# A change to a kernel

A Trainium2 kernel in Tile for eight cores. Each change is traced through the code before it is run; then its result is given, and at the end why.

## The inputs

From the reference program:

~~~python
kernel_name = 'mk_recurrent_d1_jaxref_r4_5c5fb3'
~~~

The reference program's inputs, by name, type and shape, before any split over the cores:

~~~text
L0_attn_x: bfloat16 [32, 512, 256]
L0_attn_x_proj_w: bfloat16 [64, 256]
L0_attn_dt_proj_w: bfloat16 [256, 32]
L0_attn_dt_proj_b: bfloat16 [256]
L0_attn_A_log: bfloat16 [256, 16]
L0_attn_D: bfloat16 [256]
L0_attn_x_proj_b_w: bfloat16 [64, 256]
L0_attn_dt_proj_b_w: bfloat16 [256, 32]
L0_attn_dt_proj_b_b: bfloat16 [256]
L0_attn_A_b_log: bfloat16 [256, 16]
L0_attn_D_b: bfloat16 [256]
L0_ffn_Wp1: bfloat16 [256, 128]
L0_ffn_bp1: bfloat16 [128]
L0_ffn_Wp2: bfloat16 [128, 8]
L0_ffn_bp2: bfloat16 [8]
L0_ffn_W1: bfloat16 [8, 256, 512]
L0_ffn_b1: bfloat16 [8, 512]
L0_ffn_W2: bfloat16 [8, 512, 256]
L0_ffn_b2: bfloat16 [8, 256]
L0_ffn_Wo: bfloat16 [256, 256]
L0_ffn_bo: bfloat16 [256]
~~~

## The kernel

This version passes the check below.

~~~python
import concourse.bass as bass
import concourse.tile as tile
from concourse import mybir
from concourse.kernels.custom_comms.mesh import tile_mesh_allgather_device
F32 = mybir.dt.float32
BF = mybir.dt.bfloat16
ACTF = mybir.ActivationFunctionType
ALU = mybir.AluOpType
ET = mybir.EngineType
NB, L, DI, NS, R = 4, 512, 256, 16, 32
P = "L0_attn_"
Q = "L0_ffn_"
LA = 11
SK = 4
def input_shard_spec():
    return {"L0_attn_x": (("core_a", "core_b", "hbm"), None, None)}
def is_b(b, k, s):
    if b == 0 and k == 0 and s < 2:
        return False
    if b == NB - 1 and k == 1 and s >= NS - SK:
        return False
    return s % 4 != 0
def kernel(tc, ins, outs):
    nc = tc.nc
    x_in, out = ins[P + "x"], outs[0]
    V, S, G, T, SY = nc.vector, nc.scalar, nc.gpsimd, nc.tensor, nc.sync
    from contextlib import ExitStack
    with ExitStack() as st:
        cst = st.enter_context(tc.sbuf_pool(name="cst", bufs=1))
        wk = st.enter_context(tc.sbuf_pool(name="wk", bufs=2))
        hp = st.enter_context(tc.sbuf_pool(name="hp", bufs=5))
        dgp = st.enter_context(tc.sbuf_pool(name="dgp", bufs=4))
        drp = st.enter_context(tc.tile_pool(name="drp", bufs=1, space=bass.MemoryType.DRAM))
        bxp = st.enter_context(tc.psum_pool(name="bxp", bufs=2))
        yp = st.enter_context(tc.psum_pool(name="yp", bufs=1))
        mp = st.enter_context(tc.psum_pool(name="mp", bufs=2))
        st.enter_context(tc.manual_schedule(engines={ET.PE, ET.Activation, ET.DVE, ET.Pool}))
        def ps(shape, dt=F32):
            return mp.tile(shape, dt, name="m", tag="m")
        xs = [cst.tile([128, 4, DI], BF, name="x%d" % b) for b in range(NB)]
        def ldx(b):
            SY.dma_start(out=xs[b][:], in_=x_in[b, :, :].rearrange("(j p) d -> p j d", p=128))
        xl = cst.tile([4, DI], BF, name="xl")
        pw = cst.tile([64, 2, DI], BF, name="pw")
        dtw = cst.tile([128, 2, 2, R], BF, name="dtw")
        al = cst.tile([128, 2, 2, NS], BF, name="al")
        dsm = cst.tile([128, 2, 2, 2], BF, name="dsm")
        wp1 = cst.tile([128, 2, 128], BF, name="wp1")
        wp2 = cst.tile([128, 8], BF, name="wp2")
        bp1 = cst.tile([128, 1], BF, name="bp1")
        bp2 = cst.tile([1, 8], BF, name="bp2")
        wo = cst.tile([128, 2, DI], BF, name="wo")
        bo = cst.tile([1, DI], BF, name="bo")
        ldx(0)
        S.dma_start(out=xl[:], in_=x_in[:, L - 1, :])
        names = (("dt_proj_w", "A_log", "D", "dt_proj_b"), ("dt_proj_b_w", "A_b_log", "D_b", "dt_proj_b_b"))
        G.dma_start(out=pw[:, 0, :], in_=ins[P + "x_proj_w"][:, :])
        S.dma_start(out=dtw[:, :, 0, :], in_=ins[P + names[0][0]][:, :].rearrange("(h p) r -> p h r", p=128))
        G.dma_start(out=pw[:, 1, :], in_=ins[P + "x_proj_b_w"][:, :])
        S.dma_start(out=dtw[:, :, 1, :], in_=ins[P + names[1][0]][:, :].rearrange("(h p) r -> p h r", p=128))
        S.dma_start(out=wp1[:], in_=ins[Q + "Wp1"][:, :].rearrange("(h p) d -> p h d", p=128))
        SY.dma_start(out=bp1[:], in_=ins[Q + "bp1"][:].unsqueeze(1))
        for k, (a, b_, c, d_) in enumerate(names):
            SY.dma_start(out=dsm[:, 1, k, :], in_=ins[P + d_][:].rearrange("(h p) -> p h", p=128))
        for k, (a, b_, c, d_) in enumerate(names):
            SY.dma_start(out=al[:, :, k, :], in_=ins[P + b_][:, :].rearrange("(h p) r -> p h r", p=128))
        SY.dma_start(out=wp2[:], in_=ins[Q + "Wp2"][:, :])
        SY.dma_start(out=bp2[:], in_=ins[Q + "bp2"][:].unsqueeze(0))
        for k, (a, b_, c, d_) in enumerate(names):
            SY.dma_start(out=dsm[:, 0, k, :], in_=ins[P + c][:].rearrange("(h p) -> p h", p=128))
        for b in range(1, NB):
            ldx(b)
        SY.dma_start(out=wo[:], in_=ins[Q + "Wo"][:, :].rearrange("(h p) d -> p h d", p=128))
        SY.dma_start(out=bo[:], in_=ins[Q + "bo"][:].unsqueeze(0))
        zt = wk.tile([128, 4, 512], BF, name="h1", bufs=1)
        G.memset(zt[:], 0.0)
        img = [drp.tile([16, 65536], BF, name="img%d" % k) for k in range(2)]
        for k in (1, 0):
            for q in range(4):
                SY.dma_start(out=img[k][q * 4:q * 4 + 4, :].rearrange("c (p f) -> p c f", p=128), in_=zt[:])
        ones = cst.tile([128, 128], BF, name="ones")
        ident = cst.tile([128, 128], BF, name="ident")
        identf = cst.tile([4, 4], F32, name="identf")
        mhalf = cst.tile([128, 4], F32, name="mhalf")
        mvx = cst.tile([128, NB + 1, 4, 2], F32, name="mvx")
        rsx = cst.tile([128, NB + 1, 4], F32, name="rsx")
        pre = cst.tile([128, 1], F32, name="pre")
        V.memset(ones[:], 1.0)
        V.memset(mhalf[:], -0.5)
        V.memset(mvx[:], 1.0)
        S.activation(pre[:], mhalf[:, 0:1], ACTF.Gelu)
        G.affine_select(out=ident[:], in_=ones[:], pattern=[[1, 128]], compare_op=ALU.is_equal, fill=0.0, base=0, channel_multiplier=-1)
        G.tensor_copy(identf[:], ident[:4, :4])
        at = [cst.tile([128, 1025], BF, name="a%d" % i) for i in range(LA)]
        for t in at:
            G.memset(t[:, 0:1025:512], 0.0)
        def stats(b, js):
            bs = [wk.tile([128, 6], F32, name="bs", bufs=6) for _ in js]
            for q, j in zip(bs, js):
                V.bn_stats(q[:], xs[b][:, j, :])
            for q, j in zip(bs, js):
                V.bn_aggr(mvx[:, b, j, :], q[:])
        def rstd(b, n=4):
            v = wk.tile([128, 4], F32, name="ve")
            V.tensor_scalar(v[:, 0:n], mvx[:, b, 0:n, 1], 1e-5, None, ALU.add)
            G.tensor_tensor(rsx[:, b, 0:n], v[:, 0:n], mhalf[:, 0:n], ALU.pow)
        xn = {}
        def norm(b, j):
            if j == 0:
                xn[b] = wk.tile([128, 4, DI], BF, name="xn", tag="t2", bufs=3)
            V.tensor_scalar(xn[b][:, j, :], xs[b][:, j, :], mvx[:, b, j, 0:1], rsx[:, b, j:j + 1], ALU.subtract, ALU.mult)
        xnT = [cst.tile([128, 2, 512], BF, name="xnT%d" % b) for b in range(NB)]
        def tpose_pe(b):
            m = ps([128, 2, 4, 128], BF)
            for j in range(4):
                for h in range(2):
                    T.transpose(m[:, h, j, :], xn[b][:, j, h * 128:h * 128 + 128], ident[:])
            return m[:].rearrange("p h j t -> p h (j t)")
        Wd = [[cst.tile([128, 2, DI], BF, name="Wd%d%d" % (k, q)) for q in range(2)] for k in range(2)]
        pbT = cst.tile([128, 2, 64], BF, name="pbT")
        BC = [cst.tile([128, 4, 64], BF, name="BC%d" % b) for b in range(NB)]
        de = [[cst.tile([128, 2, 512], F32, name="de%d%d" % (b, k)) for k in range(2)] for b in range(NB)]
        uT = [[cst.tile([128, 4, DI], BF, name="uT%d%d" % (b, k)) for k in range(2)] for b in range(NB)]
        CTd = [drp.tile([32, 512], BF, name="CTd%d" % b) for b in range(NB)]
        dsf = cst.tile([128, 2, 2, 2], F32, name="dsf")
        gt = [cst.tile([128, 4, DI], BF, name="gt%d" % b) for b in range(NB)]
        def bc_pe(b):
            m = ps([128, 4, 64])
            for j in range(4):
                for h in range(2):
                    T.matmul(m[:, j, :], xnT[b][:, h, j * 128:j * 128 + 128], pbT[:, h, :], start=(h == 0), stop=(h == 1))
            return m
        def sp_pe(b, k, h):
            m = ps([128, 512])
            sp_mm(m[:], b, k, h)
            return m
        def sp_mm(o, b, k, h):
            for q in range(2):
                for hi in range(2):
                    T.matmul(o, Wd[k][q][:, hi, h * 128:h * 128 + 128], xnT[b][:, hi, :], start=(q == 0 and hi == 0), stop=(q == 1 and hi == 1))
        def sp_act(m, b, k, h):
            S.activation(de[b][k][:, h, :], m[:], ACTF.Softplus, bias=dsf[:, 1, k, h:h + 1])
        def utr_pe(u):
            m = ps([128, 2, 4, 128], BF)
            for h in range(2):
                for j in range(4):
                    T.transpose(m[:, h, j, :], u[:, h, j * 128:j * 128 + 128], ident[:])
            return m
        def ut_out(b, k):
            return uT[b][k][:].rearrange("p j (h d) -> p h j d", h=2)
        def ct_pe(b):
            m = ps([32, 512])
            for h in range(2):
                T.matmul(m[:], pbT[:, h, 32:64], xnT[b][:, h, :], start=(h == 0), stop=(h == 1))
            return m
        def ct_act(m, b, eng=None):
            ct = wk.tile([32, 512], BF, name="ct")
            if eng is None:
                S.activation(ct[:], m[:], ACTF.Copy)
            else:
                eng.tensor_copy(ct[:], m[:])
            SY.dma_start(out=CTd[b][:], in_=ct[:])
        def warm(n):
            m = ps([128, 4, 128])
            for j in range(n):
                T.matmul(m[:], ones[:], ones[:].unsqueeze(1).to_broadcast([128, 4, 128]), start=(j == 0), stop=(j == n - 1))
        LR = NB
        bsl = wk.tile([128, 6], F32, name="bs", bufs=6)
        V.bn_stats(bsl[:4], xl[:])
        V.bn_aggr(mvx[:4, LR, 0, :], bsl[:4])
        rstd(LR, 1)
        bs0 = [wk.tile([128, 6], F32, name="bs", bufs=6) for _ in range(4)]
        V.bn_stats(bs0[0][:], xs[0][:, 0, :])
        V.bn_stats(bs0[1][:], xs[0][:, 1, :])
        xln = cst.tile([4, DI], F32, name="xln")
        V.tensor_scalar(xln[:], xl[:], mvx[:4, LR, 0, 0:1], rsx[:4, LR, 0:1], ALU.subtract, ALU.mult)
        V.bn_stats(bs0[2][:], xs[0][:, 2, :])
        V.bn_stats(bs0[3][:], xs[0][:, 3, :])
        for j in range(4):
            V.bn_aggr(mvx[:, 0, j, :], bs0[j][:])
        rstd(0)
        def preload(fn):
            S.activation(pre[:], mhalf[:, 0:1], fn)
        warm(9)
        mp_ = ps([128, 2, 2, 32], BF)
        for h in range(2):
            for k in range(2):
                T.transpose(mp_[:, h, k, :], pw[32:64, k, h * 128:h * 128 + 128], ident[32:64, 32:64], tile_position=(32, 0))
        m = ps([32, 2, 2, 128], BF)
        for k in range(2):
            for h in range(2):
                T.transpose(m[:, k, h, :], dtw[:, h, k, :], ident[:])
        dtwT = cst.tile([32, 2, DI], BF, name="dtwT")
        S.activation(dtwT[:].rearrange("p k (h d) -> p k h d", h=2), m[:], ACTF.Copy)
        for h in range(2):
            S.activation(pbT[:].rearrange("p h (q k s) -> p h k q s", q=2, k=2)[:, h], mp_[:, h].rearrange("p k (q s) -> p k q s", q=2), ACTF.Copy)
        m = ps([128, 2, 4])
        for h in range(2):
            T.transpose(m[:, h, :], xln[:, h * 128:h * 128 + 128], identf[:])
        xlT = cst.tile([128, 2, 4], F32, name="xlT")
        V.tensor_copy(xlT[:], m[:])
        mw = bxp.tile([128, 2, 512], F32, name="bx")
        for k in range(2):
            for hi in range(2):
                T.matmul(mw[:, k, hi * DI:hi * DI + DI], pw[0:32, k, hi * 128:hi * 128 + 128], dtwT[:, k, :], start=(hi == 0), stop=(hi == 1))
        wp1f = cst.tile([128, 2, 128], F32, name="wp1f")
        bp1f = cst.tile([128, 1], F32, name="bp1f")
        S.activation(wp1f[:], wp1[:], ACTF.Copy)
        S.activation(bp1f[:], bp1[:], ACTF.Copy)
        for k in range(2):
            S.activation(Wd[k][0][:].rearrange("p a d -> p (a d)"), mw[:, k, :], ACTF.Copy)
        m = ps([128, 4])
        for h in range(2):
            T.matmul(m[:], wp1f[:, h, :], xlT[:, h, :], start=(h == 0), stop=(h == 1))
        gl = cst.tile([128, 4], F32, name="gl")
        S.activation(gl[:], m[:], ACTF.Gelu, bias=bp1f[:, 0:1])
        preload(ACTF.Softplus)
        G.tensor_copy(dsf[:, 1], dsm[:, 1])
        for j in range(4):
            norm(0, j)
        V.tensor_tensor(Wd[0][1][:].rearrange("p a d -> p (a d)"), mw[:, 0, :], Wd[0][0][:].rearrange("p a d -> p (a d)"), ALU.subtract)
        warm(5)
        mt = tpose_pe(0)
        S.activation(xnT[0][:, 0, :], mt[:, 0, :], ACTF.Copy)
        V.tensor_copy(xnT[0][:, 1, :], mt[:, 1, :])
        V.tensor_tensor(Wd[1][1][:].rearrange("p a d -> p (a d)"), mw[:, 1, :], Wd[1][0][:].rearrange("p a d -> p (a d)"), ALU.subtract)
        warm(2)
        u = wk.tile([128, 2, 512], BF, name="u", tag="t2", bufs=3)
        for k in range(2):
            for h in range(2):
                if k == 0:
                    m = bxp.tile([128, 2, 512], F32, name="bx")[:, 0, :]
                else:
                    m = ps([128, 512])[:]
                sp_mm(m, 0, k, h)
                if k == 0 and h == 0:
                    mb = bc_pe(0)
                    V.tensor_copy(BC[0][:], mb[:])
                S.activation(de[0][k][:, h, :], m, ACTF.Softplus, bias=dsf[:, 1, k, h:h + 1])
                if k == 0:
                    V.tensor_tensor(u[:, h], de[0][0][:, h, :], xnT[0][:, h, :], ALU.mult)
        aneg = cst.tile([128, 2, 2, NS], F32, name="aneg")
        S.activation(aneg[:], al[:], ACTF.Exp)
        mu = utr_pe(u)
        for h in range(2):
            V.tensor_copy(ut_out(0, 0)[:, h], mu[:, h])
        V.tensor_scalar(aneg[:], aneg[:], -1.0, None, ALU.mult)
        ct_act(ct_pe(0), 0, V)
        rt = {"W": {}}
        def consts():
            wp2f = cst.tile([128, 8], F32, name="wp2f")
            V.tensor_copy(wp2f[:], wp2[:])
            bp2f = cst.tile([1, 8], F32, name="bp2f")
            V.tensor_copy(bp2f[:], bp2[:])
            m = ps([1, 4, 8])
            for b in range(NB):
                T.matmul(m[:, b, :], gl[:, b:b + 1], wp2f[:], start=True, stop=True)
            V.tensor_copy(dsf[:, 0], dsm[:, 0])
            dsum = cst.tile([128, 2], F32, name="dsum")
            V.tensor_tensor(dsum[:], dsf[:, 0, 0, :], dsf[:, 0, 1, :], ALU.add)
            diagd = cst.tile([128, 2, 128], BF, name="diagd")
            for h in range(2):
                V.tensor_scalar(diagd[:, h, :], ident[:], dsum[:, h:h + 1], None, ALU.mult)
            rt["diagd"] = diagd
            yield "S"
            lg = cst.tile([1, 4, 8], F32, name="lg")
            V.tensor_tensor(lg[:], m[:], bp2f[:].unsqueeze(1).to_broadcast([1, 4, 8]), ALU.add)
            mx = cst.tile([1, 4, 8], F32, name="mx")
            ix = cst.tile([1, 4, 8], mybir.dt.uint32, name="ix")
            for b in range(NB):
                V.max_with_indices(mx[:, b, :], ix[:, b, :], lg[:, b, :])
            rt["ix"] = ix
            bos = cst.tile([1, DI], BF, name="bos")
            V.tensor_scalar(bos[:], bo[:], 0.3, None, ALU.mult)
            rt["bos"] = bos
            yield "S"
        def wload(b):
            e = nc.sync.value_load(rt["ix"][0:1, b, 0:1], min_val=0, max_val=7)
            w1 = wk.tile([128, 2, 512], BF, name="w1")
            w2 = wk.tile([128, 4, DI], BF, name="w2")
            b1 = cst.tile([128, 4], BF, name="b1_%d" % b)
            b2 = cst.tile([128, 2], BF, name="b2_%d" % b)
            SY.dma_start(out=w1[:], in_=ins[Q + "W1"][bass.ds(e, 1), :, :].rearrange("e (h p) f -> p (e h) f", p=128))
            SY.dma_start(out=w2[:], in_=ins[Q + "W2"][bass.ds(e, 1), :, :].rearrange("e (h p) f -> p (e h) f", p=128))
            SY.dma_start(out=b1[:], in_=ins[Q + "b1"][bass.ds(e, 1), :].rearrange("e (h p) -> p (e h)", p=128))
            SY.dma_start(out=b2[:], in_=ins[Q + "b2"][bass.ds(e, 1), :].rearrange("e (h p) -> p (e h)", p=128))
            b1f = cst.tile([128, 4], F32, name="b1f_%d" % b)
            b2f = cst.tile([128, 2], F32, name="b2f_%d" % b)
            rt["W"][b] = (w1, w2, b1f, b2f, b1, b2)
        hold = [False]
        ready = {("de", 0), ("BC", 0)}
        ffn_up = {}
        pending = []
        def pipe(items):
            for q, (pe, post) in enumerate(items):
                c = pe()
                pending.append(lambda c=c, post=post: post(c))
                yield "S" if q == len(items) - 1 else None
        def ut_items(b, k):
            u = wk.tile([128, 2, 512], BF, name="u", tag="t2", bufs=3)
            G.tensor_tensor(u[:], de[b][k][:], xnT[b][:], ALU.mult)
            return (lambda: utr_pe(u), lambda m: S.activation(ut_out(b, k), m[:], ACTF.Copy))
        def late_u(b, k):
            it = ut_items(b, k)
            yield "S"
            yield "S"
            yield from pipe([it])
        def prep(b):
            stats(b, (0, 1))
            yield "S"
            stats(b, (2, 3))
            yield "S"
            rstd(b)
            yield "S"
            yield "S"
            nmr = wk.tile([128, 4], F32, name="nmr")
            V.scalar_tensor_tensor(nmr[:], mvx[:, b, :, 0], -1.0, rsx[:, b, :], ALU.mult, ALU.mult)
            xn[b] = wk.tile([128, 4, DI], BF, name="xn", tag="t2", bufs=3)
            for j in range(4):
                pending.append(lambda j=j: S.activation(xn[b][:, j, :], xs[b][:, j, :], ACTF.Identity, scale=rsx[:, b, j:j + 1], bias=nmr[:, j:j + 1]))
                if j % 2:
                    yield "S"
            yield from tpc(b)
            ready.add(("BC", b))
        def sp_items(b):
            return [(lambda k=k, h=h: sp_pe(b, k, h), lambda m, k=k, h=h: sp_act(m, b, k, h)) for k in range(2) for h in range(2)]
        def background():
            yield from consts()
            wload(0)
            ready.add(("BC", 0))
            yield from late_u(0, 1)
            for b in range(NB):
                if b < NB - 1:
                    wload(b + 1)
                    yield from prep(b + 1)
                f = ffn(b)
                if b < NB - 1:
                    yield from held(b, sp_items(b + 1), 6 if b else 5)
                    ready.add(("de", b + 1))
                    yield from late_u(b + 1, 0)
                f.send(None)
                yield from held(b, ffn_up[b], 6 if b else 5)
                yield from f
                if b < NB - 1:
                    yield from late_u(b + 1, 1)
        def held(b, items, ahead):
            while ep[0] < min(cur[0] + ahead, 32 * b + 32):
                yield "S"
            print('HOLD', b, cur[0], ep[0])
            hold[0] = True
            debt[0] += 1.28
            yield from pipe(items)
            hold[0] = False
            debt[0] += 1.28
            yield "S"
            print('REL', b, cur[0], ep[0])
        def tpc(b):
            def post(m):
                S.activation(xnT[b][:], m, ACTF.Copy)
            def bcpost(m):
                S.activation(BC[b][:], m[:], ACTF.Copy)
            yield from pipe([(lambda: tpose_pe(b), post)])
            yield from pipe([(lambda: bc_pe(b), bcpost), (lambda: ct_pe(b), lambda m: ct_act(m, b))])
        def ffn(b):
            w1, w2, b1f, b2f, b1, b2 = rt["W"][b]
            G.tensor_copy(b1f[:], b1[:])
            G.tensor_scalar(b2f[:], b2[:], 0.3, 1.0, ALU.mult, ALU.mult)
            h1 = wk.tile([128, 4, 512], BF, name="h1", bufs=1)
            rr = wk.tile([128, 2, 512], BF, name="rr")
            def up(f):
                m = ps([128, 512])
                for h in range(2):
                    T.matmul(m[:], w1[:, h, f * 128:f * 128 + 128], xnT[b][:, h, :], start=(h == 0), stop=(h == 1))
                return m
            def down(q):
                m = ps([128, 512])
                for f in range(4):
                    T.matmul(m[:], w2[:, f, q * 128:q * 128 + 128], h1[:, f, :], start=(f == 0), stop=(f == 3))
                return m
            def gate_pe(i):
                m = ps([128, 2, DI])
                for jj in range(2):
                    j = i * 2 + jj
                    for q in range(2):
                        T.matmul(m[:, jj, :], rr[:, q, j * 128:j * 128 + 128], wo[:, q, :], start=(jj == 0 and q == 0), stop=False)
                    T.matmul(m[:, jj, :], ones[0:1, :], rt["bos"][:], start=False, stop=False)
                    for h in range(2):
                        T.matmul(m[:, jj, h * 128:h * 128 + 128], xnT[b][:, h, j * 128:j * 128 + 128], ident[:], start=False, stop=(jj == 1 and h == 1))
                return m
            tz = {}
            def gate_act(m, i):
                mm = m[:].rearrange("p a d -> p (a d)")
                th = wk.tile([128, 512], BF, name="th", tag="t1", bufs=5)
                S.activation(th[:], mm, ACTF.Tanh, scale=0.5)
                tz[i] = (th, mm)
            def gate_mul(i):
                th, mm = tz[i]
                go = gt[b][:, i * 2:i * 2 + 2, :].rearrange("p a d -> p (a d)")
                V.scalar_tensor_tensor(go, th[:], 1.0, mm, ALU.add, ALU.mult)
            ffn_up[b] = [(lambda f=f: up(f), lambda m, f=f: S.activation(h1[:, f, :], m[:], ACTF.Gelu, bias=b1f[:, f:f + 1])) for f in range(4)]
            yield "S"
            yield from pipe([(lambda q=q: down(q), lambda m, q=q: S.activation(rr[:, q, :], m[:], ACTF.Identity, scale=0.3, bias=b2f[:, q:q + 1])) for q in range(2)])
            yield "S"
            for i in range(2):
                yield from pipe([(lambda i=i: gate_pe(i), lambda m, i=i: gate_act(m, i))])
                yield "S"
                yield "S"
                gate_mul(i)
            ready.add(("gt", b))
            print("GT", b, cur[0], ep[0])
        units = [(b, k, s) for b in range(NB) for k in range(2) for s in range(NS)]
        n = len(units)
        bx_t, h_t, hT_t, pr_t, dgB, dgC, cbt, ys = {}, {}, {}, {}, {}, {}, {}, {}
        ep, cur = [0], [0]
        def exp():
            i = ep[0]
            b, k, s = units[i]
            o = 0 if k else 1
            for h in range(2):
                S.activation(at[i % LA][:, h * 512 + 1:h * 512 + 512], de[b][k][:, h, o:o + 511], ACTF.Exp, scale=aneg[:, h, k, s:s + 1])
            ep[0] += 1
        debt = [0.0]
        def pump(i, lim):
            while ep[0] < n and ep[0] < i + LA and ("de", units[ep[0]][0]) in ready:
                if ep[0] > i + 2 and (hold[0] or debt[0] + 1.22 > lim):
                    break
                exp()
                debt[0] += 1.22
        def diag(b, c, d):
            G.affine_select(out=d, in_=BC[b][:, :, c:c + 1].to_broadcast([128, 4, 128]), pattern=[[0, 4], [1, 128]], compare_op=ALU.is_equal, fill=0.0, base=0, channel_multiplier=-1)
        def scatter(b, k):
            assert ("BC", b) in ready
            for j in range(4):
                t = img[k][:]
                dst = bass.AP(tensor=t.tensor, offset=t.offset + j * 128, ap=[[513, 128], [65536, 16]])
                SY.dma_start(out=dst, in_=BC[b][:, j, k * 16:k * 16 + 16])
        def mkB(i):
            if i >= n or i in dgB:
                return
            b, k, s = units[i]
            d = dgp.tile([128, 2, 4, 128], BF, name="dgB", bufs=6)
            if b == 0 and k == 0:
                for q in range(2):
                    diag(b, k * 16 + s + q, d[:, q])
            else:
                SY.dma_start(out=d[:].rearrange("p q j t -> p q (j t)"), in_=img[k][s:s + 2, :].rearrange("q (p f) -> p q f", p=128))
            dgB[i], dgB[i + 1] = d[:, 0], d[:, 1]
        def mkC(i):
            if i < n and not is_b(*units[i]) and i not in dgC:
                b, k, s = units[i]
                dgC[i] = dgp.tile([128, 4, 128], BF, name="dgC", bufs=SK)
                diag(b, 32 + k * 16 + s, dgC[i][:])
        def loadC(i):
            if i >= n or not is_b(*units[i]):
                return
            b, k, s = units[i]
            q = s // 4
            if (b, k, q) not in cbt:
                t = dgp.tile([128, 3, 512], BF, name="cb", bufs=3)
                r0 = k * 16 + 4 * q + 1
                SY.dma_start(out=t[:], in_=CTd[b][r0:r0 + 3, :].unsqueeze(0).to_broadcast([128, 3, 512]))
                cbt[b, k, q] = t
        def bx(i):
            if i >= n:
                return
            b, k, s = units[i]
            m = bxp.tile([128, 2, 512], F32, name="bx")
            bx_t[i] = m
            for h in range(2):
                for j in range(4):
                    T.matmul(m[:, h, j * 128:j * 128 + 128], uT[b][k][:, j, h * 128:h * 128 + 128], dgB[i][:, j, :], start=True, stop=True)
        def scan(i):
            b, k, s = units[i]
            h_t[i] = hp.tile([128, 1024], BF, name="h")
            x = bx_t[i][:].rearrange("p h t -> p (h t)")
            if k:
                V.tensor_tensor_scan(h_t[i][:][:, ::-1], at[i % LA][:, 1:1025][:, ::-1], x[:, ::-1], 0.0, ALU.mult, ALU.add)
            else:
                V.tensor_tensor_scan(h_t[i][:], at[i % LA][:, 0:1024], x, 0.0, ALU.mult, ALU.add)
        def tr(i):
            if is_b(*units[i]):
                return
            hT_t[i] = ps([128, 8, 128], BF)
            for j in range(8):
                T.transpose(hT_t[i][:, j, :], h_t[i][:, j * 128:j * 128 + 128], ident[:])
        def post_b(i):
            b, k, s = units[i]
            if is_b(b, k, s):
                p = hp.tile([128, 2, 512], BF, name="pr", bufs=3)
                c = cbt[b, k, s // 4][:, s % 4 - 1, :]
                G.tensor_tensor(p[:], h_t[i][:].rearrange("p (h t) -> p h t", h=2), c.unsqueeze(1).to_broadcast([128, 2, 512]), ALU.mult)
                pr_t[i] = p
        def post_a(i):
            if not is_b(*units[i]):
                t = hp.tile([128, 2, 4, 128], BF, name="hT", bufs=3)
                S.activation(t[:].rearrange("p h j d -> p (h j) d"), hT_t[i][:], ACTF.Copy)
                hT_t[i] = t
                debt[0] += 0.9
        def yinit(b):
            for q in range(2):
                ys[b, q] = yp.tile([128, 2, DI], F32, name="y%d" % q)
                for jj in range(2):
                    for h in range(2):
                        t0 = (q * 2 + jj) * 128
                        T.matmul(ys[b, q][:, jj, h * 128:h * 128 + 128], xnT[b][:, h, t0:t0 + 128], rt["diagd"][:, h, :], start=(jj == 0 and h == 0), stop=False)
        left = {b: n // NB for b in range(NB)}
        def cm(i):
            b, k, s = units[i]
            if left[b] == n // NB:
                yinit(b)
            left[b] -= 1
            for j in range(4):
                y = ys[b, j // 2][:, j % 2, :]
                stop = (left[b] == 0 and j % 2 == 1)
                if is_b(b, k, s):
                    for h in range(2):
                        T.matmul(y[:, h * 128:h * 128 + 128], pr_t[i][:, h, j * 128:j * 128 + 128], ident[:], start=False, stop=stop and h == 1)
                else:
                    T.matmul(y.rearrange("p (h d) -> p h d", h=2), dgC[i][:, j, :], hT_t[i][:, :, j, :], start=False, stop=stop)
        def final(b, q, eng):
            tmp = wk.tile([128, 512], F32, name="tmp")
            V.scalar_tensor_tensor(tmp[:], ys[b, q][:].rearrange("p a d -> p (a d)"), 0.5, gt[b][:, q * 2:q * 2 + 2, :].rearrange("p a d -> p (a d)"), ALU.mult, ALU.mult)
            og = wk.tile([128, 512], BF, name="og", tag="t1", bufs=5)
            eng.tensor_tensor(og[:], tmp[:], xs[b][:, q * 2:q * 2 + 2, :].rearrange("p a d -> p (a d)"), ALU.add)
            return og
        evs = {}
        def gather(b, q, og):
            ev = wk.tile([128, 8, 512], BF, name="ev")
            tile_mesh_allgather_device(tc, ev[:], og[:], "R p f -> S p R f", replica_groups=[list(range(8))])
            evs[b, q] = ev
        def store(b, q):
            for hf in range(2):
                SY.dma_start(out=out[:, :, :].rearrange("(r q) (j p) d -> q j p r d", q=4, p=128)[b, q * 2 + hf], in_=evs[b, q][:, :, hf * 256:hf * 256 + 256])
        for i in range(0, 4, 2):
            mkB(i)
        mkC(0)
        for i in range(6):
            loadC(i)
        bx(0)
        bx(1)
        bg = background()
        tail = [(i, hf) for hf in (1, 0) for i in range(n - SK, n)]
        bxh_t, hth = {}, {}
        def bxh(t):
            if t >= len(tail):
                return
            i, hf = tail[t]
            b, k, s = units[i]
            m = bxp.tile([128, 2, 512], F32, name="bx")
            bxh_t[t] = m
            for h in range(2):
                for j in (2 * hf, 2 * hf + 1):
                    T.matmul(m[:, h, j * 128:j * 128 + 128], uT[b][k][:, j, h * 128:h * 128 + 128], dgB[i][:, j, :], start=True, stop=True)
        def cmh(t):
            i, hf = tail[t]
            b = NB - 1
            for j in range(2):
                T.matmul(ys[b, hf][:, j, :].rearrange("p (h d) -> p h d", h=2), dgC[i][:, 2 * hf + j, :], hth[t][:, :, j, :], start=False, stop=(i == n - 1 and j == 1))
        post_ops = {}
        fin = {}
        pend = []
        pump(0, 1.3)
        def at_step(i, f):
            post_ops.setdefault(i, []).append(f)
        at_step(2, lambda: scatter(0, 1))
        for b in range(1, NB):
            at_step(32 * b - 12, lambda b=b: scatter(b, 0))
            at_step(32 * b + 2, lambda b=b: scatter(b, 1))
        for i in range(n - SK):
            debt[0] = max(0.0, debt[0] - 2.18)
            cur[0] = i
            for f in post_ops.pop(i, []):
                f()
            for j in range(i // 2 * 2, i + (5 if i < 12 else 9), 2):
                mkB(j)
            mkC(i + 1)
            if i == n - SK - 2:
                for j in range(n - SK, n):
                    mkC(j)
            loadC(i + 6)
            pump(i, 1.9)
            if i:
                post_a(i - 1)
            for f in pending:
                f()
                debt[0] += 0.57
            pending.clear()
            pump(i, 3.0)
            scan(i)
            if i + 2 < n - SK:
                bx(i + 2)
            else:
                bxh(i + 2 - (n - SK))
            tr(i)
            pend.append((i + (3 if is_b(*units[i]) else 2), i))
            for e in [e for e in pend if e[0] <= i]:
                cm(e[1])
                pend.remove(e)
            post_b(i)
            for q in range(0 if i < 1 else 2 if i < 4 or is_b(*units[i]) else 1):
                if next(bg, "S") == "S":
                    break
            b = units[i][0]
            if i % 32 == 31 and b < NB - 1:
                for q in range(2):
                    at_step(i + 5, lambda b=b, q=q: fin.__setitem__((b, q), final(b, q, G)))
                    at_step(i + 7 + 6 * q, lambda b=b, q=q: gather(b, q, fin[b, q]))
                    at_step(i + 12 + 6 * q, lambda b=b, q=q: store(b, q))
        post_a(n - SK - 1)
        for _ in bg:
            raise AssertionError("background work left")
        b = NB - 1
        for t in range(len(tail)):
            i, hf = tail[t]
            lo = hf * 256
            if hf:
                h_t[i] = hp.tile([128, 1024], BF, name="h")
            for h in range(2):
                o = h * 512 + lo
                V.tensor_tensor_scan(h_t[i][:, o:o + 256][:, ::-1], at[i % LA][:, 1 + o:1 + o + 256][:, ::-1], bxh_t[t][:, h, lo:lo + 256][:, ::-1], 0.0 if hf else h_t[i][:, o + 256:o + 257], ALU.mult, ALU.add)
            if t == SK + 1:
                assert not pend
                og1 = final(b, 1, V)
                gather(b, 1, og1)
            bxh(t + 2)
            m = ps([128, 4, 128], BF)
            for h in range(2):
                for j in range(2):
                    o = h * 512 + lo + j * 128
                    T.transpose(m[:, h * 2 + j, :], h_t[i][:, o:o + 128], ident[:])
            ht = hp.tile([128, 2, 4, 128], BF, name="hT", bufs=3)
            S.activation(ht[:, :, 0:2, :], m[:].rearrange("p (h j) d -> p h j d", h=2), ACTF.Copy)
            hth[t] = ht
            if pend and t:
                cm(pend.pop(0)[1])
            if t:
                cmh(t - 1)
        cmh(len(tail) - 1)
        og0 = final(b, 0, V)
        gather(b, 0, og0)
        store(b, 1)
        store(b, 0)
~~~

## The check

Each version is built for the chip and then run in the instruction-level simulator with its race detector on. The run must end, and the outputs must be finite and agree with the reference within bounds. A version can fail by a data race, a semaphore race, a deadlock, NaN or inf, wrong values, a read of memory that it has not written, or a refusal by the build. The simulator fills memory that was never written with NaN and refuses most reads of bytes that still belong to an earlier tile. Tile gives a tile its slot at its first write; tiles of one tag take their slots in the order in which the code first writes them, while other ready work may be reordered; a deadlock over slots is found when the kernel is built. The race detector takes semaphore waits and drains, with what follows from them, as order. Queue order serves between TensorE's matmuls and transposes, except in the row-tile case below; on another engine it does not order a compute instruction's write after an earlier compute instruction's read, whatever the distance. It also counts as data races, when nothing orders them, two engines on one PSUM bank and 32-partition quadrant, reads included; two matmuls from different row tiles of one tiling mode into one bank and quadrant; and two Pool instructions in which different Q7 cores both read or both write the same 16 partitions, the cores being counted from each operand's start partition. A wait on an engine's compute instruction covers its earlier compute instructions. Most reads of SBUF or PSUM bytes last written under another tensor's name are refused, padding included.

## Change 1, to the kernel above

~~~diff
--- before.py
+++ after.py
@@ -51,19 +51,20 @@
         bp2 = cst.tile([1, 8], BF, name="bp2")
         wo = cst.tile([128, 2, DI], BF, name="wo")
         bo = cst.tile([1, DI], BF, name="bo")
-        ldx(0)
-        S.dma_start(out=xl[:], in_=x_in[:, L - 1, :])
         names = (("dt_proj_w", "A_log", "D", "dt_proj_b"), ("dt_proj_b_w", "A_b_log", "D_b", "dt_proj_b_b"))
+        for q in range(2):
+            SY.dma_start(out=xs[0][:, 2 * q:2 * q + 2, :], in_=x_in[0, q * 256:q * 256 + 256, :].rearrange("(j p) d -> p j d", p=128))
+        for k, (a, b_, c, d_) in enumerate(names):
+            S.dma_start(out=al[:, :, k, :], in_=ins[P + b_][:, :].rearrange("(h p) r -> p h r", p=128))
         G.dma_start(out=pw[:, 0, :], in_=ins[P + "x_proj_w"][:, :])
         S.dma_start(out=dtw[:, :, 0, :], in_=ins[P + names[0][0]][:, :].rearrange("(h p) r -> p h r", p=128))
         G.dma_start(out=pw[:, 1, :], in_=ins[P + "x_proj_b_w"][:, :])
         S.dma_start(out=dtw[:, :, 1, :], in_=ins[P + names[1][0]][:, :].rearrange("(h p) r -> p h r", p=128))
-        S.dma_start(out=wp1[:], in_=ins[Q + "Wp1"][:, :].rearrange("(h p) d -> p h d", p=128))
-        SY.dma_start(out=bp1[:], in_=ins[Q + "bp1"][:].unsqueeze(1))
         for k, (a, b_, c, d_) in enumerate(names):
             SY.dma_start(out=dsm[:, 1, k, :], in_=ins[P + d_][:].rearrange("(h p) -> p h", p=128))
-        for k, (a, b_, c, d_) in enumerate(names):
-            SY.dma_start(out=al[:, :, k, :], in_=ins[P + b_][:, :].rearrange("(h p) r -> p h r", p=128))
+        SY.dma_start(out=xl[:], in_=x_in[:, L - 1, :])
+        SY.dma_start(out=wp1[:], in_=ins[Q + "Wp1"][:, :].rearrange("(h p) d -> p h d", p=128))
+        SY.dma_start(out=bp1[:], in_=ins[Q + "bp1"][:].unsqueeze(1))
         SY.dma_start(out=wp2[:], in_=ins[Q + "Wp2"][:, :])
         SY.dma_start(out=bp2[:], in_=ins[Q + "bp2"][:].unsqueeze(0))
         for k, (a, b_, c, d_) in enumerate(names):
@@ -88,7 +89,9 @@
         V.memset(ones[:], 1.0)
         V.memset(mhalf[:], -0.5)
         V.memset(mvx[:], 1.0)
-        S.activation(pre[:], mhalf[:, 0:1], ACTF.Gelu)
+        S.activation(pre[:], mhalf[:, 0:1], ACTF.Exp)
+        eps = cst.tile([128, 1], F32, name="eps")
+        V.memset(eps[:], 1e-5)
         G.affine_select(out=ident[:], in_=ones[:], pattern=[[1, 128]], compare_op=ALU.is_equal, fill=0.0, base=0, channel_multiplier=-1)
         G.tensor_copy(identf[:], ident[:4, :4])
         at = [cst.tile([128, 1025], BF, name="a%d" % i) for i in range(LA)]
@@ -164,23 +167,15 @@
             m = ps([128, 4, 128])
             for j in range(n):
                 T.matmul(m[:], ones[:], ones[:].unsqueeze(1).to_broadcast([128, 4, 128]), start=(j == 0), stop=(j == n - 1))
+        def preload(fn):
+            S.activation(pre[:], eps[:, 0:1], fn)
         LR = NB
-        bsl = wk.tile([128, 6], F32, name="bs", bufs=6)
-        V.bn_stats(bsl[:4], xl[:])
-        V.bn_aggr(mvx[:4, LR, 0, :], bsl[:4])
-        rstd(LR, 1)
-        bs0 = [wk.tile([128, 6], F32, name="bs", bufs=6) for _ in range(4)]
-        V.bn_stats(bs0[0][:], xs[0][:, 0, :])
-        V.bn_stats(bs0[1][:], xs[0][:, 1, :])
-        xln = cst.tile([4, DI], F32, name="xln")
-        V.tensor_scalar(xln[:], xl[:], mvx[:4, LR, 0, 0:1], rsx[:4, LR, 0:1], ALU.subtract, ALU.mult)
-        V.bn_stats(bs0[2][:], xs[0][:, 2, :])
-        V.bn_stats(bs0[3][:], xs[0][:, 3, :])
-        for j in range(4):
-            V.bn_aggr(mvx[:, 0, j, :], bs0[j][:])
-        rstd(0)
-        def preload(fn):
-            S.activation(pre[:], mhalf[:, 0:1], fn)
+        aneg = cst.tile([128, 2, 2, NS], F32, name="aneg")
+        S.activation(aneg[:], al[:], ACTF.Exp)
+        V.tensor_scalar(aneg[:], aneg[:], -1.0, None, ALU.mult)
+        preload(ACTF.Sqrt)
+        stats(0, (0, 1))
+        stats(0, (2, 3))
         warm(9)
         mp_ = ps([128, 2, 2, 32], BF)
         for h in range(2):
@@ -192,61 +187,83 @@
                 T.transpose(m[:, k, h, :], dtw[:, h, k, :], ident[:])
         dtwT = cst.tile([32, 2, DI], BF, name="dtwT")
         S.activation(dtwT[:].rearrange("p k (h d) -> p k h d", h=2), m[:], ACTF.Copy)
-        for h in range(2):
-            S.activation(pbT[:].rearrange("p h (q k s) -> p h k q s", q=2, k=2)[:, h], mp_[:, h].rearrange("p k (q s) -> p k q s", q=2), ACTF.Copy)
-        m = ps([128, 2, 4])
-        for h in range(2):
-            T.transpose(m[:, h, :], xln[:, h * 128:h * 128 + 128], identf[:])
-        xlT = cst.tile([128, 2, 4], F32, name="xlT")
-        V.tensor_copy(xlT[:], m[:])
+        sd = wk.tile([128, 4], F32, name="ve")
+        S.activation(sd[:], mvx[:, 0, :, 1], ACTF.Sqrt, bias=eps[:, 0:1])
+        V.reciprocal(rsx[:, 0, :], sd[:])
+        for j in range(4):
+            norm(0, j)
         mw = bxp.tile([128, 2, 512], F32, name="bx")
         for k in range(2):
             for hi in range(2):
                 T.matmul(mw[:, k, hi * DI:hi * DI + DI], pw[0:32, k, hi * 128:hi * 128 + 128], dtwT[:, k, :], start=(hi == 0), stop=(hi == 1))
+        S.activation(Wd[0][0][:].rearrange("p a d -> p (a d)"), mw[:, 0, :], ACTF.Copy)
+        preload(ACTF.Softplus)
         wp1f = cst.tile([128, 2, 128], F32, name="wp1f")
         bp1f = cst.tile([128, 1], F32, name="bp1f")
-        S.activation(wp1f[:], wp1[:], ACTF.Copy)
-        S.activation(bp1f[:], bp1[:], ACTF.Copy)
-        for k in range(2):
-            S.activation(Wd[k][0][:].rearrange("p a d -> p (a d)"), mw[:, k, :], ACTF.Copy)
-        m = ps([128, 4])
-        for h in range(2):
-            T.matmul(m[:], wp1f[:, h, :], xlT[:, h, :], start=(h == 0), stop=(h == 1))
-        gl = cst.tile([128, 4], F32, name="gl")
-        S.activation(gl[:], m[:], ACTF.Gelu, bias=bp1f[:, 0:1])
-        preload(ACTF.Softplus)
         G.tensor_copy(dsf[:, 1], dsm[:, 1])
-        for j in range(4):
-            norm(0, j)
+        G.tensor_copy(wp1f[:], wp1[:])
+        G.tensor_copy(bp1f[:], bp1[:])
         V.tensor_tensor(Wd[0][1][:].rearrange("p a d -> p (a d)"), mw[:, 0, :], Wd[0][0][:].rearrange("p a d -> p (a d)"), ALU.subtract)
         warm(5)
         mt = tpose_pe(0)
         S.activation(xnT[0][:, 0, :], mt[:, 0, :], ACTF.Copy)
         V.tensor_copy(xnT[0][:, 1, :], mt[:, 1, :])
+        for h in range(2):
+            S.activation(pbT[:].rearrange("p h (q k s) -> p h k q s", q=2, k=2)[:, h], mp_[:, h].rearrange("p k (q s) -> p k q s", q=2), ACTF.Copy)
+        S.activation(Wd[1][0][:].rearrange("p a d -> p (a d)"), mw[:, 1, :], ACTF.Copy)
+        bsl = wk.tile([128, 6], F32, name="bs", bufs=6)
+        V.bn_stats(bsl[:4], xl[:])
+        V.bn_aggr(mvx[:4, LR, 0, :], bsl[:4])
+        rstd(LR, 1)
         V.tensor_tensor(Wd[1][1][:].rearrange("p a d -> p (a d)"), mw[:, 1, :], Wd[1][0][:].rearrange("p a d -> p (a d)"), ALU.subtract)
-        warm(2)
+        xln = cst.tile([4, DI], F32, name="xln")
+        V.tensor_scalar(xln[:], xl[:], mvx[:4, LR, 0, 0:1], rsx[:4, LR, 0:1], ALU.subtract, ALU.mult)
         u = wk.tile([128, 2, 512], BF, name="u", tag="t2", bufs=3)
-        for k in range(2):
-            for h in range(2):
-                if k == 0:
-                    m = bxp.tile([128, 2, 512], F32, name="bx")[:, 0, :]
-                else:
-                    m = ps([128, 512])[:]
-                sp_mm(m, 0, k, h)
-                if k == 0 and h == 0:
-                    mb = bc_pe(0)
-                    V.tensor_copy(BC[0][:], mb[:])
-                S.activation(de[0][k][:, h, :], m, ACTF.Softplus, bias=dsf[:, 1, k, h:h + 1])
-                if k == 0:
-                    V.tensor_tensor(u[:, h], de[0][0][:, h, :], xnT[0][:, h, :], ALU.mult)
-        aneg = cst.tile([128, 2, 2, NS], F32, name="aneg")
-        S.activation(aneg[:], al[:], ACTF.Exp)
+        m0 = bxp.tile([128, 2, 512], F32, name="bx")[:, 0, :]
+        sp_mm(m0, 0, 0, 0)
+        S.activation(de[0][0][:, 0, :], m0, ACTF.Softplus, bias=dsf[:, 1, 0, 0:1])
+        m1 = ps([128, 512])
+        sp_mm(m1[:], 0, 0, 1)
+        S.activation(de[0][0][:, 1, :], m1[:], ACTF.Softplus, bias=dsf[:, 1, 0, 1:2])
+        preload(ACTF.Exp)
+        stats(1, (0, 1))
+        stats(1, (2, 3))
+        rstd(1)
+        mb = bc_pe(0)
+        V.tensor_copy(BC[0][:], mb[:])
+        mc = ct_pe(0)
+        for h in range(2):
+            V.tensor_tensor(u[:, h], de[0][0][:, h, :], xnT[0][:, h, :], ALU.mult)
+            if h == 0:
+                ct_act(mc, 0, V)
         mu = utr_pe(u)
+        V.tensor_copy(dsf[:, 0], dsm[:, 0])
+        dsum = cst.tile([128, 2], F32, name="dsum")
+        V.tensor_tensor(dsum[:], dsf[:, 0, 0, :], dsf[:, 0, 1, :], ALU.add)
+        diagd = cst.tile([128, 2, 128], BF, name="diagd")
+        for h in range(2):
+            V.tensor_scalar(diagd[:, h, :], ident[:], dsum[:, h:h + 1], None, ALU.mult)
         for h in range(2):
             V.tensor_copy(ut_out(0, 0)[:, h], mu[:, h])
-        V.tensor_scalar(aneg[:], aneg[:], -1.0, None, ALU.mult)
-        ct_act(ct_pe(0), 0, V)
-        rt = {"W": {}}
+        gl = cst.tile([128, 4], F32, name="gl")
+        xlT = cst.tile([128, 2, 4], F32, name="xlT")
+        rt = {"W": {}, "diagd": diagd}
+        def early():
+            def xt_pe():
+                m = ps([128, 2, 4])
+                for h in range(2):
+                    T.transpose(m[:, h, :], xln[:, h * 128:h * 128 + 128], identf[:])
+                return m
+            def gl_pe():
+                m = ps([128, 4])
+                for h in range(2):
+                    T.matmul(m[:], wp1f[:, h, :], xlT[:, h, :], start=(h == 0), stop=(h == 1))
+                return m
+            yield from pipe([(xt_pe, lambda m: S.activation(xlT[:], m[:], ACTF.Copy))])
+            yield from held(0, [(gl_pe, lambda m: S.activation(gl[:], m[:], ACTF.Gelu, bias=bp1f[:, 0:1]))]
+                            + [(lambda h=h: sp_pe(0, 1, h), lambda m, h=h: sp_act(m, 0, 1, h)) for h in range(2)], 4, 16)
+            debt[0] += 1.28
+            ready.add(("de", 0, 1))
         def consts():
             wp2f = cst.tile([128, 8], F32, name="wp2f")
             V.tensor_copy(wp2f[:], wp2[:])
@@ -255,13 +272,6 @@
             m = ps([1, 4, 8])
             for b in range(NB):
                 T.matmul(m[:, b, :], gl[:, b:b + 1], wp2f[:], start=True, stop=True)
-            V.tensor_copy(dsf[:, 0], dsm[:, 0])
-            dsum = cst.tile([128, 2], F32, name="dsum")
-            V.tensor_tensor(dsum[:], dsf[:, 0, 0, :], dsf[:, 0, 1, :], ALU.add)
-            diagd = cst.tile([128, 2, 128], BF, name="diagd")
-            for h in range(2):
-                V.tensor_scalar(diagd[:, h, :], ident[:], dsum[:, h:h + 1], None, ALU.mult)
-            rt["diagd"] = diagd
             yield "S"
             lg = cst.tile([1, 4, 8], F32, name="lg")
             V.tensor_tensor(lg[:], m[:], bp2f[:].unsqueeze(1).to_broadcast([1, 4, 8]), ALU.add)
@@ -288,7 +298,7 @@
             b2f = cst.tile([128, 2], F32, name="b2f_%d" % b)
             rt["W"][b] = (w1, w2, b1f, b2f, b1, b2)
         hold = [False]
-        ready = {("de", 0), ("BC", 0)}
+        ready = {("de", 0, 0), ("BC", 0)}
         ffn_up = {}
         pending = []
         def pipe(items):
@@ -306,13 +316,14 @@
             yield "S"
             yield from pipe([it])
         def prep(b):
-            stats(b, (0, 1))
-            yield "S"
-            stats(b, (2, 3))
-            yield "S"
-            rstd(b)
-            yield "S"
-            yield "S"
+            if b > 1:
+                stats(b, (0, 1))
+                yield "S"
+                stats(b, (2, 3))
+                yield "S"
+                rstd(b)
+                yield "S"
+                yield "S"
             nmr = wk.tile([128, 4], F32, name="nmr")
             V.scalar_tensor_tensor(nmr[:], mvx[:, b, :, 0], -1.0, rsx[:, b, :], ALU.mult, ALU.mult)
             xn[b] = wk.tile([128, 4, DI], BF, name="xn", tag="t2", bufs=3)
@@ -325,10 +336,11 @@
         def sp_items(b):
             return [(lambda k=k, h=h: sp_pe(b, k, h), lambda m, k=k, h=h: sp_act(m, b, k, h)) for k in range(2) for h in range(2)]
         def background():
+            yield from early()
+            it = ut_items(0, 1)
             yield from consts()
+            yield from pipe([it])
             wload(0)
-            ready.add(("BC", 0))
-            yield from late_u(0, 1)
             for b in range(NB):
                 if b < NB - 1:
                     wload(b + 1)
@@ -336,15 +348,16 @@
                 f = ffn(b)
                 if b < NB - 1:
                     yield from held(b, sp_items(b + 1), 6 if b else 5)
-                    ready.add(("de", b + 1))
+                    for k in range(2):
+                        ready.add(("de", b + 1, k))
                     yield from late_u(b + 1, 0)
                 f.send(None)
                 yield from held(b, ffn_up[b], 6 if b else 5)
                 yield from f
                 if b < NB - 1:
                     yield from late_u(b + 1, 1)
-        def held(b, items, ahead):
-            while ep[0] < min(cur[0] + ahead, 32 * b + 32):
+        def held(b, items, ahead, top=32):
+            while ep[0] < min(cur[0] + ahead, 32 * b + top):
                 yield "S"
             print('HOLD', b, cur[0], ep[0])
             hold[0] = True
@@ -421,7 +434,7 @@
             ep[0] += 1
         debt = [0.0]
         def pump(i, lim):
-            while ep[0] < n and ep[0] < i + LA and ("de", units[ep[0]][0]) in ready:
+            while ep[0] < n and ep[0] < i + LA and ("de",) + units[ep[0]][:2] in ready:
                 if ep[0] > i + 2 and (hold[0] or debt[0] + 1.22 > lim):
                     break
                 exp()
~~~

### Trace

1. Hunks in order.
 - Loads: `xs[0]` arrives as two DMAs of two row blocks each. `al` moves to the S queue; `xl` and `wp1` move to SY.
 - `pre` is first written by Exp. A new `eps` [128,1] F32 tile is memset by V, and `preload` now reads it.
 - The last-token block and b=0 stats are re-ordered. `aneg` is made early.
 - b=0 rstd becomes Sqrt plus `V.reciprocal`, with `sd` on tag "ve".
 - `pbT` evacuation of `mp_` moves behind `warm(5)` and `tpose_pe(0)` (tag "m", 2 banks). `wp1f` and `bp1f` go to Pool.
 - Softplus for (b0,k1), the `xlT` copy and `gl` move to `early()`. `diagd` moves before the loop.
 - `stats(1)` and `rstd(1)` run up front, and `prep` skips them for b=1.
 - The `ready` keys for "de" gain k. `held` gains `top`.

2. Loads. For q=0, `xs[0][:, 0:2, :]` takes rows 0..255 with j=2; for q=1, blocks 2..3 take rows 256..511. Row j*128+p lands at [p,j], as in `ldx`. `al[:, :, k, :]` is written for k=0 and k=1 before the Exp reads it. `xl`, `wp1`, `bp1` and `dsm[:,1]` are each still written once. All bytes are covered.

3. `eps`. Who writes it before its first read? `V.memset(eps[:], 1e-5)` stands above `preload(ACTF.Sqrt)`, and the first `pre` Exp reads `mhalf`, memset earlier. Sqrt of 1e-5 is finite, and so are Softplus and Exp of it.

4. Sqrt path. `stats(0,(0,1))` and `stats(0,(2,3))` fill `mvx[:,0,0..3,:]`. `S.activation(sd[:], mvx[:, 0, :, 1], ACTF.Sqrt, bias=eps[:, 0:1])` gives sqrt(var+1e-5) in fp32, and `V.reciprocal` inverts it. The Trainium skill's ScalarE page warns about the Rsqrt enum and advises VectorE's reciprocal with a Sqrt; its measured sqrt error of 58 ULP is far below bf16 rounding. Only `norm(0,j)` for b=0 uses this, and the router's fp32 path keeps the pow. Values hold.

5. Tag "m", the changed lifetime. First writes run: warm(9)=#1, `mp_`=#2, dtw transposes=#3, warm(5)=#4, `mt`=#5. `mp_` is now read only by the `pbT` activations, which on ACT follow the `xnT[0]` copy of #5. Can #4 get a bank? #1 has no reader and ends, so #3 takes its bank. #3's only reader is the `dtwT` activation, earlier in program order, so #3 is released. With allocation from free slots, #4 takes #3's bank, #5 takes it again after #4, and `mp_` keeps the other.
 A strict rotation would put #4 on `mp_`'s bank, and PE would wait on `pbT`, which waits on `mt`, which waits on PE: a cycle. The allocator is described as taking slots from a free pool at first write, so this closes, though it rests on that behaviour.

6. Later "m" tiles before the loop: `m1`, `mb`, `mc`, `mu`. `mt` and `mp_` are both read before `m1`. `m1` is read by Softplus and `mb` by the BC copy before `mc`/`mu` need a third bank; `ct_act(mc, 0, V)` sits at h==0, before `utr_pe`. Two banks suffice. On bxp, `mw` and `m0` hold two slots; `mw`'s last read is the `Wd[1][1]` subtract and `m0`'s is the Softplus, both before `bx(0)`.

7. PSUM sharing. S reads `mw[:,1,:]` while V may read `mw[:,0,:]`: each half is 512 fp32 = 2 KiB, hence separate banks. The S and V reads of `mt` share a bank, but they go through one tile, and the dependency tracking serialises same-bank pairs of two engines. `mp_` uses one row tile only, and its bank is reused only behind ACT's read. No conflict remains.

8. `early()` by hand. `pump(0,1.3)` forces three exps: ep=3, debt 3.66. i=0: debt 1.48, the second pump reaches ep=4. i=1: debt 0.52, ep=5; after `tr(1)`, `xt_pe` is issued and "S" breaks. i=2: ep=6; `post_a(1)` frees hT and pending writes `xlT`. `held` tests 6 < min(6,16): false, so HOLD; `gl_pe` and `sp_pe(0,1,0)` take both banks. Unit 2 is B, so no `tr`. i=3: both posts run and free them; `sp_pe(0,1,1)` follows. i=4: its post runs after one forced exp (ep=7), then `tr(4)`; the generator clears hold. i=5: REL, `ready.add(("de", 0, 1))`, `ut_items` and `consts`.
 Does anything read `de[0][1]` or `gl` before its writer in program order? `ut_items(0, 1)` follows the posts of i=3 and i=4; `consts` reads `gl` at i=5, written at i=3. Neither does.

9. The `ready` keys. `pump` looks up `("de",) + units[ep[0]][:2]`, such as ("de",0,0). The three adders use exactly (tag,b,k). Unit 16 becomes eligible at i=5 with ep near 7, so `held(0,…,4,16)` never stalled and no scan outruns its exp. `uT[0][1]` is copied from the pending list at i=8, while `bx(16)` is issued at i=14.

10. Moved reads. `rt["diagd"]` exists before `yinit(0)` at i=2. `wload(0)` follows `consts`, so `rt["ix"]` is set. `prep(1)` reads `mvx[:,1]` and `rsx[:,1]`, written by the early stats and rstd; it starts at i=8, well before `scatter(1,0)` at step 20. Tag "t2" order is `xn[0]`, `u`, u(0,1), `xn[1]`: three slots, the first two already consumed.

11. Pool additions: `wp1f`, `bp1f` and `rstd` start at partition 0 and touch only SBUF, so core k keeps its own 16 partitions. `rstd(LR,1)` reads all 128 rows of `mvx[:,4,0,1]`; rows 4..127 hold the memset 1.0.

12. SBUF in bytes: cst about 112520, wk 50384, hp 22528, dgp 25600, giving 211032; rounding small tiles to 32 B adds about 1030, near 212064 of about 212,800. `eps` adds 32. The gather helper's own space is not printed, and is unchanged. It fits. PSUM stays 4+2+2 banks.

13. Weighing: no unordered access, unwritten read or illegal operand was found. The riskiest change is the long hold on `mp_`; it closes by the `dtwT` activation releasing #3 ahead of `warm(5)`. If slots rotated instead, the first failure would be a slot deadlock at build. The forecast is a pass.

Verdict before the run: it passes the check (chance of passing: 84 in 100).

### Result

The version read memory that it had not written, or went out of bounds.

~~~text
concourse.bass_interp.WorkerFailure: Worker process crashed during simulation: 1 (exit code 1), 2 (exit code 1), 3 (exit code 1), 4 (exit code 1), 5 (exit code 1), 6 (exit code 1), 7 (exit code 1), 8 (exit code 1)
Worker 1 raised RuntimeError: Attempt to read data for sbuf tensor gt0_239 (id: 71) accessed memory that's uninitialized
(The other workers' errors are in this exception's `raised`, and on stderr.)
~~~

## Trying a fix

The message names `gt0_239`, the tile `gt[0]`: it is read before it is written. `final(0, q)` reads it for both q at step 36 (31 + 5). Recounting the debts, `early()` starts `prep(1)` at step 8, the second HOLD comes at 18 and the third at 26. The downs follow at 29 and `gate_pe(0)` at 31. Two waits after each gate put `gate_mul(0)` at 34 with `gate_pe(1)`, and `gate_mul(1)` at 37. So `final(0, 1)` reads blocks 2 and 3 of `gt[0]` unwritten. The added `yield from early()` set this off. Moving `final` later is no cure: `yinit(1)` at step 34 needs the single y slots, and later `bx` matmuls queue behind it. The gate itself must come two steps earlier, with `gate_pe(1)` ahead of `yinit(1)`. One wait per gate gives that.

~~~diff
--- before.py
+++ after.py
@@ -418,5 +418,4 @@
                 yield from pipe([(lambda i=i: gate_pe(i), lambda m, i=i: gate_act(m, i))])
                 yield "S"
-                yield "S"
                 gate_mul(i)
             ready.add(("gt", b))
~~~

Each tanh is still issued one step after its gate matmuls and before its multiply. `gate_pe(1)` moves to step 33 and `gate_mul(1)` to the end of 35, one step before `final`, with no slack. `yinit(1)` waits for the `final` of step 36, whose TensorE inputs are already queued. For b=1 the count gives step 63 against 68, and later batches have room. The two `m` banks are freed in program order. A miscounted debt or a race hidden by the first fault remains the risk. Chance of passing: 85 in 100.

The patched version passed the check.

The run confirms that with one wait per gate nothing reads `gt[0]` unwritten and no slot deadlock follows; it does not confirm the step counts, and the patched version was not run on a chip. The patch cures the fault by issuing the writer ahead of its reader. It gives up one step between the tanh and its multiply in every batch, and by the same count leaves b=0 no slack. The waits behind `6 if b else 5` are another place where a mend could be tried.

## Why change 1 failed

The rule comes from the message and the stated check: unwritten bytes may not be read, and here program order must put `gate_mul(1)` before `final(0, 1, G)`.

What protected these lines before the change was the exp lead. There the first b=0 hold was reached at step 14 with `ep` 20, above the 19 needed, and opened at once. `early()` holds `pump` from the end of step 2 to the end of step 4 and charges three times 1.28. The hold is then reached earlier, at step 12, but with `ep` 15 where 17 is needed, so it waits six steps; the next, reached at 24 with `ep` 28, waits two.

A chip would be harmed: the code multiplies by stale SBUF instead of the gate.

The trace in hindsight. Step 8 stopped its hand run at i=5, and step 9 concluded only that `held(0,…,4,16)` "never stalled"; neither carried `debt` and `ep` on to `yield from held(b, sp_items(b + 1), 6 if b else 5)`. Step 10 checked moved reads but never visited `gt[0]`, whose writer had been delayed without its line being edited. It was assumed that the background still met the fixed deadlines in `at_step`.

Continuing the same arithmetic (2.18 off per step, 1.22 per exp, 0.57 per post, 0.9 per `post_a`, 1.28 at each end of a hold) shows the late `gate_mul(1)`.

The events that step 8 lists recount correctly. Step 13 called the long hold on `mp_` the riskiest change, but the fault lay in the pacing, which it did not weigh. Step 5's worry about `mp_` did not come about: the failure arose in simulation, after the build, and the patched version keeps that code.

To carry over. When a change adds work to a paced background generator whose results are read at fixed step numbers, run the pacing counters on to the last write each deadline needs, and compare the two step numbers.
